# A change to a kernel

A Trainium2 kernel in raw Bass. Each change is traced through the code before it is run; then its result is given, and at the end why.

## The inputs

From the reference program:

~~~python
kernel_name = 'mk_pixart_seq_d4_seqx_r8_1edab1'
~~~

The reference program's inputs, by name, type and shape:

~~~text
x: float32 [16, 128, 128]
cond_1024: float32 [16, 128]
ctx_1024: float32 [16, 77, 128]
mask_BxS2_bf1: bool [16, 77]
mask_SxS_bk0: bool [128, 128]
L0_xcond_adaLN_W: float32 [128, 1152]
L0_xcond_adaLN_b: float32 [1152]
L0_xcond_norm1_w: float32 [128]
L0_xcond_qkv_W: float32 [128, 384]
L0_xcond_attn_out_W: float32 [128, 128]
L0_xcond_normc_w: float32 [128]
L0_xcond_cq_W: float32 [128, 128]
L0_xcond_ck_W: float32 [128, 128]
L0_xcond_cv_W: float32 [128, 128]
L0_xcond_co_W: float32 [128, 128]
L0_xcond_norm2_w: float32 [128]
L0_xcond_mlp_W1: float32 [128, 512]
L0_xcond_mlp_b1: float32 [512]
L0_xcond_mlp_W2: float32 [512, 128]
L0_xcond_mlp_b2: float32 [128]
L1_xcond_Wq: float32 [128, 128]
L1_xcond_bq: float32 [128]
L1_xcond_Wkv: float32 [128, 256]
L1_xcond_bkv: float32 [256]
L1_xcond_Wp: float32 [128, 128]
L1_xcond_bp: float32 [128]
L1_xcond_Wss_q: float32 [128, 256]
L1_xcond_bss_q: float32 [256]
L1_xcond_Wss_kv: float32 [128, 256]
L1_xcond_bss_kv: float32 [256]
L2_xcond_ada_w: float32 [128, 768]
L2_xcond_ada_b: float32 [768]
L2_xcond_qkv_w: float32 [128, 384]
L2_xcond_qkv_b: float32 [384]
L2_xcond_self_o_w: float32 [128, 128]
L2_xcond_self_o_b: float32 [128]
L2_xcond_norm2_g: float32 [128]
L2_xcond_norm2_b: float32 [128]
L2_xcond_q_w: float32 [128, 128]
L2_xcond_q_b: float32 [128]
L2_xcond_kv_w: float32 [128, 256]
L2_xcond_kv_b: float32 [256]
L2_xcond_cross_o_w: float32 [128, 128]
L2_xcond_cross_o_b: float32 [128]
L2_xcond_mlp_w1: float32 [128, 512]
L2_xcond_mlp_b1: float32 [512]
L2_xcond_mlp_w2: float32 [512, 128]
L2_xcond_mlp_b2: float32 [128]
L3_xcond_ln_gamma: float32 [128]
L3_xcond_ln_beta: float32 [128]
L3_xcond_Wq: float32 [128, 128]
L3_xcond_Wk: float32 [128, 128]
L3_xcond_Wv: float32 [128, 128]
L3_xcond_router_W: float32 [384, 3]
L3_xcond_router_b: float32 [3]
L3_xcond_e_w1: float32 [3, 384, 256]
L3_xcond_e_b1: float32 [3, 256]
L3_xcond_e_w2: float32 [3, 256, 128]
L3_xcond_e_b2: float32 [3, 128]
L3_xcond_gate_w1: float32 [384, 128]
L3_xcond_gate_b1: float32 [128]
L3_xcond_gate_w2: float32 [128, 128]
L3_xcond_gate_b2: float32 [128]
L3_xcond_out_w: float32 [128, 128]
L3_xcond_out_b: float32 [128]
~~~

## The kernel

This version passes the check below. Parts that the changes do not touch are left out, as marked.

~~~python
from contextlib import ExitStack
import numpy as np
import concourse.bass as bass
from concourse import mybir
F32 = mybir.dt.float32
BF16 = mybir.dt.bfloat16
U8 = mybir.dt.uint8
ACT = mybir.ActivationFunctionType
ALU = mybir.AluOpType
AX = mybir.AxisListType.X
B, T, D, C = 16, 128, 128, 77
H, HD = 16, 8
GB = 4
NS = B // GB
N = GB * T
NC = GB * C
HALF = T // 2
BIG = 2.0 ** 100
SCALE = float(HD) ** -0.5
S_PARTS = [("ada0", 9), ("ssq", 2), ("sskv", 2), ("ada2", 6), ("e1a", 6), ("g1a", 1)]
W_PARTS = [("qkv0", 3), ("wp1", 1), ("so2", 1), ("co2", 1), ("ck0", 1), ("cv0", 1), ("ao0", 1), ("cq0", 1),
           ("co0", 1), ("wkv1", 2), ("m10", 4), ("m20", 4), ("wq1", 1), ("qkv2", 3), ("q2", 1), ("kv2", 2),
           ("m12", 4), ("m22", 4), ("q3", 1), ("k3", 1), ("v3", 1), ("e1", 12), ("e2", 6), ("g1", 2), ("g2", 1),
           ("ow3", 1)]
NW_FIRST = 8
def block_table(parts):
    at, n = {}, 0
    for name, k in parts:
        at[name] = n
        n += k
    return at, n
S_AT, NSW = block_table(S_PARTS)
W_AT, NW = block_table(W_PARTS)
C_PARTS = [("modb", 21), ("n1", 1), ("nc", 1), ("n2", 1), ("g2", 1), ("b2", 1), ("gam", 1), ("bet", 1),
           ("bq1", 1), ("bk1", 1), ("bv1", 1), ("qb2", 1), ("kb2", 1), ("vb2", 1), ("cq2", 1), ("ck2", 1),
           ("cv2", 1), ("m10", 4), ("m12", 4), ("hmask", 16)]
C_AT, NCOL = block_table(C_PARTS)
T_ANCHOR, T_COND, NT = 18, 25, 26
MODS = ([(S_AT["ada0"] + c, 0) for c in (0, 1, 3, 4, 6, 7)] + [(S_AT["ssq"] + c, 1) for c in (0, 1)]
        + [(S_AT["sskv"] + c, 1) for c in (0, 1)] + [(S_AT["ada2"] + c, 1) for c in (0, 1, 3, 4)]
        + [(S_AT["e1a"] + c, 0) for c in range(6)] + [(S_AT["g1a"], 0)])
NORMS = [(0, 1, "n1"), (2, 3, "nc"), (4, 5, "n2"), (7, 6, None), (9, 8, None), (10, 11, None), None,
         (12, 13, None), None]
GATES = [(S_AT["ada0"] + 2, 0), (S_AT["ada0"] + 5, 0), (S_AT["ada0"] + 8, 0), (S_AT["ada2"] + 2, 1),
         (S_AT["ada2"] + 5, 1)]
NG = len(GATES)
R_M0, R_P1, R_S2, R_C2, R_M2, R_OUT, R_GATE, R_E = 0, 1, 2, 3, 4, 5, 6, 7
NR = 10
FOLDED = [(R_P1, "bv1", "wp1"), (R_S2, "vb2", "so2"), (R_C2, "cv2", "co2")]
NLN, NAT = 9, 5
ATT = [dict(kw=T, q="qkv0", k=1, v=2, bq=None, bk=None, o="ao0", row=None, gate=0),
# ... lines 52 to 55 left out
KBLK = [W_AT["qkv0"] + 1, W_AT["ck0"], W_AT["wkv1"], W_AT["qkv2"] + 1, W_AT["kv2"]]
VBLK = [W_AT["qkv0"] + 2, W_AT["cv0"], W_AT["wkv1"] + 1, W_AT["qkv2"] + 2, W_AT["kv2"] + 1]
X3_PARTS = ["q", "k", "v", "s", "pt", "ev", "lg", "lt"] + [f"h{c}" for c in range(7)] + ["e0", "e1", "e2", "rt", "g", "y"]
ORDER = [(0, 0), (0, 1), (1, 0), (0, 2), (1, 1), (2, 0), (0, 3), (1, 2), (2, 1), (3, 0),
         (1, 3), (2, 2), (3, 1), (4, 0), (2, 3), (3, 2), (4, 1), (3, 3), (4, 2), (4, 3)]
POS = {block: p for p, block in enumerate(ORDER)}
JOBS = len(ORDER) * GB
END = 16 * len(ORDER)
def along(*units):
    return [(share, u) for share, *us in units for u in us]
CHAINS = [
# ... lines 67 to 85 left out
TAILS = [(16 * 14, 16 * 18), (16 * 17, END + 16), (16 * 19, END + 60), (END + 16, END + 76)]
def chain_slots(k, s):
    if k == NAT:
        return TAILS[s]
    end = 16 * POS[k, s] - 6
    if k:
        return 16 * (POS[k - 1, s] + 1), end
    return max(16 * POS[k, s] - 28, 0), end
def values_slot(k, s):
    p = POS[k, s]
    before = [q for (_, s2), q in POS.items() if s2 % 2 == s % 2 and q < p]
    return 16 * (max(before) + 1) if before else 0
# ... lines 98 to 100 left out
        for k, chain in enumerate(CHAINS):
# ... lines 102 to 111 left out
PLACED = placed()
UNITS = [("B", u, 0) for _, u in CHAINS[0]] + [("START", None, None)]
# ... lines 114 to 123 left out
def lin_bank(st, s, job):
    return LIN_AT[(st, s, job)] % 2
def lin_turn(st, s, job):
    return LIN_AT[(st, s, job)] // 2 + 1
def order_of(s, *wanted):
    return [u[0] for kind, u, s2 in UNITS if kind == "B" and s2 == s and u in wanted]
def groups_of(unit):
    return [s for kind, u, s in UNITS if kind == "B" and u == unit]
GATED = ["o0", "o1", "m0", "o3", "m1", "x3"]
LN_ORDER = [[int(st[1:]) for st in order_of(s, *((f"l{k}", "stat") for k in range(NLN)))] for s in range(NS)]
GATED_ORDER = [order_of(s, *((st, "y") for st in GATED)) for s in range(NS)]
GATE_USES = [(u[0], s) for kind, u, s in UNITS if kind == "B" and u[1] == "y" and u[0] in GATED and u[0] != "x3"]
QB_ORDER = [(int(u[0][1:]), s) for kind, u, s in UNITS if kind == "B" and u[0][0] == "p" and u[1] == "q"]
NGB = 4
assert all(groups_of(("x3", part)) == groups_of(("x3", "s")) for part in X3_PARTS)
assert all(groups_of(("p0", part)) == list(range(NS)) for part in "kq")
def norm_turn(k, s):
    return LN_ORDER[s].index(k) + 1
def gated_turn(st, s):
    return GATED_ORDER[s].index(st) + 1
def job_turn(j, part=0, per=1):
    return j * per + part + 1
def job_of(j):
    return ORDER[j // GB] + (j % GB,)
def last_job(k, s):
    return POS[k, s] * GB + GB - 1
def x3_turn(s):
    return groups_of(("x3", "s")).index(s) + 1
def build(nc, x_in, ctx_in, ctxT_in, condT_in, ws_in, w_in, col_in, vcol_in, row_in, rw_in, rb_in, gb_in, mqk_in, mkq_in,
          mc_in, cos_in, sin_in, ident_in, ind_in, onesp_in, out):
    ctx = ExitStack()
    with ctx:
        def sb(name, shape, dt=F32):
            return ctx.enter_context(nc.sbuf_tensor(name, shape, dt))
        def ps(name, shape, dt=F32):
            return ctx.enter_context(nc.psum_tensor(name, shape, dt))
        def sem(name):
            return ctx.enter_context(nc.semaphore(name))
        lin = ps("lin", [128, 2, 512])
        big = ps("big", [128, 4, 512])
        avp = ps("avp", [128, 512])
        mtp = ps("mtp", [128, 1024], BF16)
        W = sb("W", [128, NW, 128])
# ... lines 167 to 176 left out
        ident = sb("ident", [128, 128])
# ... lines 178 to 184 left out
        onesp = sb("onesp", [128, 4, 32])
# ... lines 186 to 194 left out
        xs, ctxs, ctxT, mv, bst, rstd, xn, hT, qT, qb, kT, oT = [], [], [], [], [], [], [], [], [], [], [], []
        for s in range(NS):
# ... lines 197 to 206 left out
            kT.append(sb(f"kT{s}", [128, N]))
            oT.append(sb(f"oT{s}", [128, N]))
        ctx_t = [t[0:C].rearrange("p (b d) -> p b d", b=GB) for t in ctxs]
        ctxh = [t[:, 0:NC] for t in ctxs]
        Vp2 = [sb(f"Vp{i}", [128, GB, H, 32]) for i in range(2)]
        hid2 = [sb(f"hid{i}", [128, 7, N]) for i in range(2)]
        Vp, hid = ([pair[s % 2] for s in range(NS)] for pair in (Vp2, hid2))
        gring = sb("gring", [128, NGB, GB, 128])
        WS = hid[1][:].rearrange("p c n -> p (c n)")[:, 0:NSW * 128].rearrange("p (k d) -> p k d", d=128)
        row, row_left, row_left2 = (hid[0][0:NR, 4, i * D:(i + 1) * D] for i in range(3))
        row_part = sb("row_part", [NR, 3, D], BF16)
        vcol = hid[0][:, 5, 0:3 * NR].rearrange("p (c r) -> p c r", r=NR)
        mx3 = [sb(f"mx3{s}", [128, 4, GB]) for s in range(NS)]
        pr3 = [sb(f"pr3{s}", [128, 3, GB, 3]) for s in range(NS)]
        lgT = [qT[s][0:3, :] for s in range(NS)]
        qm = sb("qm", [128, 2, 4, T])
        kbm = sb("kbm", [128, 2, 4, 128], BF16)
        P = sb("P", [128, H, T])
        gbrow, grow = (P[0:B, i * NG:(i + 1) * NG, :].rearrange("p g d -> p (g d)") for i in range(2))
        mhl = sb("mhl", [128, 128], BF16)
        mT = sb("mT", [128, T], BF16)
        rden = sb("rden", [128, T])
        gdram = nc.dram_tensor("gate_rows", (B, NG * 128), F32, kind="Internal").ap()
        cond_in, consts_in, w_first_in, w_rest_in = (sem(n) for n in ("cond_in", "consts_in", "w_first_in", "w_rest_in"))
        gate_rows_out = sem("gate_rows_out")
        x_in_s = [sem(f"x_loaded{s}") for s in range(NS)]
        ctx_in_s = [sem(f"ctx_loaded{s}") for s in range(NS)]
        g_in = [sem(f"gates_loaded{i}") for i in range(NGB)]
        stored = [sem(f"stored{s}") for s in range(NS)]
        zeroed = sem("zeroed")
        silu_done = sem("silu_done")
        mods_done, modv_done, tab_done = sem("mods_done"), sem("modv_done"), sem("tab_done")
        mask_in = sem("mask_in")
        gates_mm, grow_done = sem("gates_mm"), sem("grow_done")
        setup_dve = sem("setup_dve")
        rows_done, rows_in = sem("rows_done"), sem("rows_in")
        bias_mm = sem("bias_mm")
        lin_full = [sem(f"lin_full{i}") for i in range(2)]
        lin_free = [sem(f"lin_free{i}") for i in range(2)]
        ln_bn, ln_stats, ln_eps, ln_rstd, ln_xn = ([sem(f"{n}{s}") for s in range(NS)] for n in (
            "ln_bn", "ln_stats", "ln_eps", "ln_rstd", "ln_xn"))
        rope_parts, rope_q, rope_k, qb_ready = (sem(n) for n in ("rope_parts", "rope_q", "rope_k", "qb_ready"))
        heads_ready = sem("heads_ready")
        qm_ready, kbm_ready = sem("qm_ready"), sem("kbm_ready")
        s_full, m_ready, mt_full, mt_ready = (sem(n) for n in (
            "s_full", "m_ready", "mt_full", "mt_ready"))
        st_full, st_free, av_full, rden_ready, av_free = (sem(n) for n in (
            "st_full", "st_free", "av_full", "rden_ready", "av_free"))
        x_ready = [sem(f"x_ready{s}") for s in range(NS)]
        x3_max, x3_neg, x3_sum, x3_rec, x3_p = (sem(n) for n in ("x3_max", "x3_neg", "x3_sum", "x3_rec", "x3_p"))
        r3_max, r3_exp, r3_sum, r3_rec, r3_p = (sem(n) for n in ("r3_max", "r3_exp", "r3_sum", "r3_rec", "r3_p"))
        NCOND, NCONST, NREST = 4, 13, 3
        gate_of = {"o0": 0, "o1": 1, "m0": 2, "o3": 3, "m1": 4}
        def wblk(name, k=0, n=1):
            a = W_AT[name] + k
            return W[:, a, :] if n == 1 else W[:, a:a + n, :]
        def c_(name, k=0):
            a = C_AT[name] + k
            return col[:, a:a + 1]
        def hold(eng):
            eng.nop(nofuse=True)
        def lin_ready(eng, st, s, job):
            eng.wait_ge(lin_full[lin_bank(st, s, job)], lin_turn(st, s, job))
        def lin_taken(eng, st, s, job):
            eng.wait_ge(lin_free[lin_bank(st, s, job)], lin_turn(st, s, job) + 1)
            hold(eng)
        def lin_ap(st, s, job, p=128):
            return lin[0:p, lin_bank(st, s, job), :]
        def diag(s, kw):
            v = Vp[s][0:kw]
            return bass.AP(tensor=v.tensor, offset=v.offset, ap=[list(v.ap[0]), [128, 16], [40, 4], [1, 8]])
        def res_ready(eng, st, s):
            before = {"l0": None, "l1": "o0", "l2": "o1", "l3": "m0", "l5": "o2", "l6": "o3", "l7": "o4", "l8": "m1"}[st]
            if before in GATED:
                eng.wait_ge(x_ready[s], gated_turn(before, s))
            elif before:
                lin_taken(eng, before, s, "y")
        block = ctx.enter_context(nc.Block())
        @block.sync
        def _(sp):
# ... lines 287 to 299 left out
            def gates(n):
                st, s = GATE_USES[n]
                g = gate_of[st]
                src = gdram[s * GB:(s + 1) * GB, g * 128:(g + 1) * 128]
                sp.dma_start(gring[:, n % NGB], src.partition_broadcast(128)).then_inc(g_in[n % NGB], 16)
# ... lines 305 to 307 left out
            used = 0
            for kind, u, s in UNITS:
                if kind == "B" and u[1] == "y" and u[0] in GATED:
                    sp.wait_ge(x_ready[s], gated_turn(u[0], s))
                    if u[0] == "x3":
                        sp.dma_start(out[:, s * GB:(s + 1) * GB, :], xs[s][:]).then_inc(stored[s], 16)
                    else:
                        used += 1
                        if used + NGB <= len(GATE_USES):
                            gates(used + NGB - 1)
            for s in range(NS):
                sp.wait_ge(stored[s], 16)
        @block.gpsimd
        def _(pool):
            nc.gpsimd.memset(mhalf[:], -0.5).then_inc(zeroed, 1)
            for i in range(2):
                nc.gpsimd.memset(Vp2[i][:], 0.0).then_inc(zeroed, 1)
            pool.wait_ge(heads_ready, 1)
            pool.wait_ge(zeroed, 3)
            def norm(k, s):
                t = C if k == 4 else 128
                eps = 1e-6 if k in (5, 6, 7) else 1e-5
                pool.wait_ge(ln_stats[s], norm_turn(k, s))
                hold(pool)
                nc.gpsimd.tensor_scalar(rstd[s][0:t, 0, :], mv[s][0:t, :, 1], eps, None, ALU.add).then_inc(ln_eps[s], 1)
                pool.wait_ge(ln_eps[s], norm_turn(k, s))
                nc.gpsimd.tensor_tensor(rstd[s][0:t, 1, :], rstd[s][0:t, 0, :], mhalf[0:t, :],
                                        ALU.pow).then_inc(ln_rstd[s], 1)
            mask = hm4[:].unsqueeze(2)
            def keys(j):
                a, s, b = job_of(j)
                kw = ATT[a]["kw"]
                if a == 0:
                    pool.wait_ge(rope_k, s + 1)
                else:
                    lin_taken(pool, f"p{a}", s, "k")
                if j >= 2:
                    pool.wait_ge(s_full, job_turn(j - 2, 1, 2))
                k = kT[s][:, b * kw:(b + 1) * kw].unsqueeze(1)
                nc.gpsimd.tensor_tensor(kbm[:, j % 2, :, 0:kw], k.broadcast_to([128, 4, kw]),
                                        mask.broadcast_to([128, 4, kw]), ALU.mult).then_inc(kbm_ready, 1)
            def queries(j):
                a, s, b = job_of(j)
                if a == 0:
                    pool.wait_ge(rope_q, s + 1)
                else:
                    lin_taken(pool, f"p{a}", s, "q")
                if j >= 2:
                    pool.wait_ge(st_full, job_turn(j - 2, 1, 2))
                q = qT[s][:, b * T:(b + 1) * T].unsqueeze(1)
                nc.gpsimd.tensor_tensor(qm[:, j % 2], q.broadcast_to([128, 4, T]),
                                        mask.broadcast_to([128, 4, T]), ALU.mult).then_inc(qm_ready, 1)
            for kind, u, s in UNITS:
                if kind == "START":
# ... lines 362 to 371 left out
        def _(act):
            act.wait_ge(cond_in, 16 * NCOND)
            nc.scalar.activation(scondT[:], condT[:], ACT.Silu).then_inc(silu_done, 1)
            act.dma_start(W[:, 0:NW_FIRST, :], w_in[:, 0:NW_FIRST, :]).then_inc(w_first_in, 16)
            for i in range(NREST):
                a, b = (NW_FIRST + (NW - NW_FIRST) * k // NREST for k in (i, i + 1))
                act.dma_start(W[:, a:b, :], w_in[:, a:b, :]).then_inc(w_rest_in, 16)
            act.wait_ge(grow_done, 1)
            act.dma_start(gdram, grow).then_inc(gate_rows_out, 16)
            act.wait_ge(rows_done, 1)
            for i in range(3):
                act.dma_start(rowb[i:i + 1], row_part[:, i, :]).then_inc(rows_in, 16)
            act.wait_ge(consts_in, 16 * NCONST)
            act.wait_ge(tab_done, 1)
            def copy_out(st, s, job, dst, src, bias=None):
                lin_ready(act, st, s, job)
                kw = {} if bias is None else {"bias": bias}
                nc.scalar.activation(dst, src, ACT.Identity, **kw).then_inc(lin_free[lin_bank(st, s, job)], 1)
            def norm(k, s):
                st, t = f"l{k}", (C if k == 4 else 128)
                lin_ready(act, st, s, "t")
                src = lin_ap(st, s, "t")
                dst = ctxh[s] if k == 4 else hT[s][:]
                for b in range(GB):
                    i = nc.scalar.activation(dst[:, b * t:(b + 1) * t], src[:, b * t:(b + 1) * t], ACT.Identity,
                                             bias=tab[:, 2 * k + 1, s * GB + b:s * GB + b + 1],
                                             scale=tab[:, 2 * k, s * GB + b:s * GB + b + 1])
                i.then_inc(lin_free[lin_bank(st, s, "t")], 1)
            def project(a, s, part):
                A, st = ATT[a], f"p{a}"
                if a > 0 and part != "v":
                    dst, n, bias = (qT, N, A["bq"]) if part == "q" else (kT, GB * A["kw"], A["bk"])
                    copy_out(st, s, part, dst[s][:, 0:n], lin_ap(st, s, part)[:, 0:n], c_(bias) if bias else None)
            def exps(j, half):
                a, s, b = job_of(j)
                act.wait_ge(st_full, job_turn(j, half, 2))
                hidden = {} if ATT[a]["kw"] == T else {
                    "bias": maskcol[:, s * GB + b:s * GB + b + 1] if a == 1 else padcol[:]}
                nc.scalar.activation(P[:, 8 * half:8 * half + 8, :],
                                     big[:, 2 * half:2 * half + 2, :].rearrange("p g (h q) -> p (g h) q", h=4),
                                     ACT.Exp, scale=SCALE, **hidden).then_inc(st_free, 1)
            def mlp(k, s, c):
                st = f"m{k}"
                lin_ready(act, st, s, f"h{c}")
                nc.scalar.activation(hid[s][:, c, :], lin_ap(st, s, f"h{c}"), ACT.Gelu_apprx_tanh,
                                     bias=c_("m10" if k == 0 else "m12", c)).then_inc(
                                         lin_free[lin_bank(st, s, f"h{c}")], 1)
            def mixture(s, part):
                st = "x3"
                if part == "k":
                    copy_out(st, s, "k", kT[s][:, 0:NC], lin_ap(st, s, "k")[:, 0:NC])
                elif part == "s":
                    act.wait_ge(x3_neg, x3_turn(s))
                    lin_ready(act, st, s, "s")
                    for b in range(GB):
                        i = nc.scalar.activation(xn[s][:, b, 0:C], lin_ap(st, s, "s")[:, b * C:(b + 1) * C], ACT.Exp,
# ... lines 428 to 433 left out
                elif part == "lt":
                    lin_taken(act, st, s, "lt")
                    nc.scalar.activation(pr3[s][:, 1], pr3[s][:, 0], ACT.Exp).then_inc(r3_exp, 1)
                elif part[0] == "h":
                    c = int(part[1:])
                    lin_ready(act, st, s, part)
                    for b in range(GB):
                        i = nc.scalar.activation(hid[s][:, c, b * T:(b + 1) * T],
# ... lines 442 to 444 left out
                elif part == "rt":
                    copy_out(st, s, "rt", oT[s][:], lin_ap(st, s, "rt"))
                elif part == "g":
                    lin_ready(act, st, s, "g")
                    nc.scalar.activation(hid[s][:, 5, :], lin_ap(st, s, "g"), ACT.Sigmoid).then_inc(
                        lin_free[lin_bank(st, s, "g")], 1)
            for kind, u, s in UNITS:
                if kind == "START":
                    act.wait_ge(gate_rows_out, 16)
                elif kind == "A" and s == 0:
                    exps(u, 0)
                    exps(u, 1)
                elif kind == "B":
                    st, part = u
                    k = int(st[1:])
                    if part == "t":
                        norm(k, s)
                    elif st[0] == "p":
                        project(k, s, part)
                    elif st[0] == "m" and part != "y":
                        mlp(k, s, int(part[1:]))
                    elif st == "x3":
                        mixture(s, part)
        @block.vector
        def _(dve):
            v = nc.vector
            n_setup = [0]
            def chain(i):
                n_setup[0] += 1
                i.then_inc(setup_dve, 1)
                dve.wait_ge(setup_dve, n_setup[0])
            v.memset(rowb[:], 0.0).then_inc(lin_free[0], 1)
            chain(v.memset(mcb[:], 0.0))
            v.memset(rden[:], 0.0).then_inc(lin_free[1], 1)
            v.memset(oneb[:], 1.0)
            chain(v.memset(mhl[:], 0.0))
            v.memset(mT[:], 0.0).then_inc(av_free, 1)
            v.memset(mhl[0:1, 0:1], 0.0).then_inc(st_free, 2)
            dve.wait_ge(consts_in, 16 * NCONST)
            dve.wait_ge(cond_in, 16 * NCOND)
            v.tensor_copy(identb[:], ident[:])
            v.tensor_reduce(hm4[:], col[:, C_AT["hmask"]:C_AT["hmask"] + H].rearrange("p (g h) -> p h g", h=4), AX,
                            ALU.add).then_inc(heads_ready, 1)
            chain(v.tensor_reduce(sel4[:], ident[:].rearrange("p (g c) -> p c g", c=32)[:, 0:4, :], AX, ALU.add))
            v.tensor_scalar(indb[:], sel4[:].unsqueeze(2).broadcast_to([128, 4, 128]), -1.0, None, ALU.mult)
            for dst, src in ((mqk, mqk8), (mkq, mkq8), (mcb[0:1, 0:B * C], mc8)):
                v.tensor_scalar(dst[:], src[:], -1.0, BIG, ALU.add, ALU.mult)
            chain(v.tensor_reduce(padcol[:], ident[:, C:128], AX, ALU.add))
            v.tensor_scalar(padcol[:], padcol[:], -4.0 * BIG, None, ALU.mult).then_inc(mask_in, 1)
            dve.wait_ge(mods_done, 1)
            v.tensor_scalar(maskcol[:], big[:, 3, 0:B], SCALE, padcol[:], ALU.mult, ALU.add)
            chain(v.tensor_tensor(modv[:], big[:, 0, 0:21 * B].rearrange("p (c b) -> p c b", b=B),
                                  col[:, 0:21].unsqueeze(2).broadcast_to([128, 21, B]), ALU.add))
            for k, site in enumerate(NORMS):
                if site is None:
                    for r, nm in enumerate(("g2", "b2") if k == 6 else ("gam", "bet")):
                        v.tensor_copy(tab[:, 2 * k + r, :], c_(nm).broadcast_to([128, B]))
                    continue
                shift, scale, wcol = site
                w = c_(wcol) if wcol else 1.0
                v.tensor_scalar(tab[:, 2 * k, :], modv[:, scale, :], 1.0, w, ALU.add, ALU.mult)
                v.tensor_copy(tab[:, 2 * k + 1, :], modv[:, shift, :])
            v.tensor_copy(tab[:, T_ANCHOR:T_ANCHOR + 7, :], modv[:, 14:21, :])
            chain(v.tensor_copy(tab[:, T_COND, :], condT[:]))
            dve.wait_ge(w_first_in, 16)
            for i in range(2):
                wv = wblk("qkv0", i).rearrange("p (h t j) -> p h t j", t=2, j=4)
                rv = Wrot[:, i, :].rearrange("p (h t j) -> p h t j", t=2, j=4)
                v.tensor_scalar(rv[:, :, 0, :], wv[:, :, 1, :], -1.0, None, ALU.mult)
                i_ = v.tensor_copy(rv[:, :, 1, :], wv[:, :, 0, :])
            i_.then_inc(tab_done, 1)
# ... lines 516 to 544 left out
            def apply(k, s):
                t = C if k == 4 else 128
                src = ctx_t[s] if k == 4 else xs[s]
                dve.wait_ge(ln_stats[s], norm_turn(k, s))
                dve.wait_ge(ln_rstd[s], norm_turn(k, s))
                for b in range(GB):
                    i = v.tensor_scalar((ctx_t if k == 4 else xn)[s][0:t, b, :], src[0:t, b, :], mv[s][0:t, b, 0:1],
                                        rstd[s][0:t, 1, b:b + 1], ALU.subtract, ALU.mult)
                i.then_inc(ln_xn[s], 1)
            def values(a, s):
                st, kw = f"p{a}", ATT[a]["kw"]
                earlier = [p for (_, s2), p in POS.items() if s2 % 2 == s % 2 and p < POS[a, s]]
                if earlier:
                    dve.wait_ge(av_full, job_turn(max(earlier) * GB + GB - 1))
                lin_ready(dve, st, s, "v")
                v.tensor_copy(diag(s, kw), lin_ap(st, s, "v", kw).rearrange(
                    "p (c h d) -> p c h d", h=4, d=8)).then_inc(lin_free[lin_bank(st, s, "v")], 1)
            def project(a, s, part):
# ... lines 563 to 566 left out
                if a == 0:
# ... lines 568 to 570 left out
                    for job, tbl, to in ((part + "a", cosT, dst), (part + "b", sinT, oT)):
                        lin_ready(dve, st, s, job)
                        v.tensor_tensor(to[s][:].rearrange("p (b t) -> p b t", b=GB),
                                        lin_ap(st, s, job).rearrange("p (b t) -> p b t", b=GB),
                                        tbl[:].unsqueeze(1).broadcast_to([128, GB, T]), ALU.mult).then_inc(
                                            lin_free[lin_bank(st, s, job)], 1)
                    lin_taken(dve, st, s, part + "a")
                    lin_taken(dve, st, s, part + "b")
                    v.tensor_tensor(dst[s][:], dst[s][:], oT[s][:], ALU.add).then_inc(done, 1)
                if part == "q":
                    if a == 0:
                        dve.wait_ge(rope_q, s + 1)
                    else:
                        lin_taken(dve, st, s, "q")
                    v.tensor_copy(qb[s][:], qT[s][:]).then_inc(qb_ready, 1)
            def maxima(j, half):
                kw = ATT[job_of(j)[0]]["kw"]
                dve.wait_ge(s_full, job_turn(j, half, 2))
                v.tensor_reduce(mhl[:].rearrange("p (g c) -> p g c", c=32)[:, 2 * half:2 * half + 2, 0:4],
                                big[:, 2 * half:2 * half + 2, 0:4 * kw].rearrange("p g (h k) -> p g h k", h=4), AX,
                                ALU.max).then_inc(m_ready, 1)
            def turned(j):
                dve.wait_ge(mt_full, job_turn(j))
                v.tensor_copy(mT[:], mtp[:, 0:T]).then_inc(mt_ready, 1)
            def normalise(j):
                _, s, b = job_of(j)
                n = job_turn(j)
                dve.wait_ge(av_full, n)
                v.reciprocal(rden[:], avp[:, T:2 * T]).then_inc(rden_ready, 1)
                dve.wait_ge(rden_ready, n)
                v.tensor_tensor(oT[s][:, b * T:(b + 1) * T], avp[:, 0:T], rden[:], ALU.mult).then_inc(av_free, 1)
            def add_result(st, s, gate):
                lin_ready(dve, st, s, "y")
                y = lin_ap(st, s, "y").rearrange("p (b d) -> p b d", b=GB)
                free = lin_free[lin_bank(st, s, "y")]
                if gate is None:
                    v.tensor_tensor(xs[s][:], xs[s][:], y, ALU.add).then_inc(free, 1)
                else:
                    gy = oT[s][:].rearrange("p (b d) -> p b d", b=GB)
                    v.tensor_tensor(gy, y, gate, ALU.mult).then_inc(free, 1)
                    lin_taken(dve, st, s, "y")
                    v.tensor_tensor(xs[s][:], xs[s][:], gy, ALU.add).then_inc(x_ready[s], 1)
            def mixture(s, part):
                st = "x3"
# ... lines 615 to 621 left out
                elif part == "s":
                    lin_ready(dve, st, s, "s")
                    v.tensor_reduce(mx3[s][:, 0, :], lin_ap(st, s, "s")[:, 0:NC].rearrange("p (b c) -> p b c", b=GB), AX,
                                    ALU.max).then_inc(x3_max, 1)
                    dve.wait_ge(x3_max, one)
                    v.tensor_scalar(mx3[s][:, 1, :], mx3[s][:, 0, :], -float(D) ** -0.5, None,
                                    ALU.mult).then_inc(x3_neg, 1)
                elif part == "pt":
                    lin_taken(dve, st, s, "s")
                    v.tensor_reduce(mx3[s][:, 2, :], xn[s][:, :, 0:C], AX, ALU.add).then_inc(x3_sum, 1)
                    dve.wait_ge(x3_sum, one)
                    v.reciprocal(mx3[s][:, 3, :], mx3[s][:, 2, :]).then_inc(x3_rec, 1)
                    dve.wait_ge(x3_rec, one)
                    v.tensor_tensor(xn[s][:, :, 0:C], xn[s][:, :, 0:C],
                                    mx3[s][:, 3, :].unsqueeze(2).broadcast_to([128, GB, C]), ALU.mult).then_inc(x3_p, 1)
                    lin_ready(dve, st, s, "pt")
                    v.tensor_copy(oT[s][0:C, :], lin_ap(st, s, "pt", C)).then_inc(lin_free[lin_bank(st, s, "pt")], 1)
                elif part == "lt":
                    lin_ready(dve, st, s, "lt")
                    lt = lin_ap(st, s, "lt")[:, 0:3 * GB].rearrange("p (b e) -> p b e", e=3)
                    v.tensor_reduce(mx3[s][:, 0, :], lt, AX, ALU.max).then_inc(r3_max, 1)
                    dve.wait_ge(r3_max, one)
                    v.tensor_tensor(pr3[s][:, 0], lt, mx3[s][:, 0, :].unsqueeze(2).broadcast_to([128, GB, 3]),
                                    ALU.subtract).then_inc(lin_free[lin_bank(st, s, "lt")], 1)
                elif part == "h2":
                    dve.wait_ge(r3_exp, one)
                    v.tensor_reduce(mx3[s][:, 1, :], pr3[s][:, 1], AX, ALU.add).then_inc(r3_sum, 1)
                    dve.wait_ge(r3_sum, one)
                    v.reciprocal(mx3[s][:, 2, :], mx3[s][:, 1, :]).then_inc(r3_rec, 1)
                    dve.wait_ge(r3_rec, one)
                    v.tensor_tensor(pr3[s][:, 2], pr3[s][:, 1], mx3[s][:, 2, :].unsqueeze(2).broadcast_to([128, GB, 3]),
                                    ALU.mult).then_inc(r3_p, 1)
                elif part[0] == "e" and part != "ev":
                    e = int(part[1:])
# ... lines 656 to 704 left out
        def _(pe):
            mm = nc.tensor.matmul
            pe.wait_ge(cond_in, 16 * NCOND)
            pe.wait_ge(silu_done, 1)
            for c, (blk, silu) in enumerate(MODS):
                i = mm(big[:, 0, c * B:(c + 1) * B], WS[:, blk, :], (scondT if silu else condT)[:], start=True, stop=True)
            pe.wait_ge(mask_in, 1)
            for b in range(B):
                i = mm(big[:, 3, b:b + 1], mcb[:, b * C:b * C + 128], oneb[:, 0:1], start=True, stop=True)
            i.then_inc(mods_done, 1)
            for c, (blk, silu) in enumerate(GATES):
                dst = big[0:B, 1, c * 128:(c + 1) * 128] if c < 4 else avp[0:B, 0:128]
                i = mm(dst, (scondT if silu else condT)[:], WS[:, blk, :], start=True, stop=True)
            i.then_inc(gates_mm, 1)
            pe.wait_ge(consts_in, 16 * NCONST)
            pe.wait_ge(w_first_in, 16)
            for c, (_, _, wn) in enumerate(FOLDED):
                i = mm(big[0:NR, 2, 0:128], vcol[:, c, :], wblk(wn), start=(c == 0), stop=(c == len(FOLDED) - 1))
            i.then_inc(bias_mm, 1)
            pe.wait_ge(tab_done, 1)
            def take(st, s, job):
                pe.wait_ge(lin_free[lin_bank(st, s, job)], lin_turn(st, s, job))
            def give(st, s, job, i):
                i.then_inc(lin_full[lin_bank(st, s, job)], 1)
            def linear(st, s, job, parts, n, m=128):
                take(st, s, job)
                for c, (w, a) in enumerate(parts):
                    i = mm(lin_ap(st, s, job, m)[:, 0:n], w, a, start=(c == 0), stop=(c == len(parts) - 1))
                give(st, s, job, i)
            def tokens(st, s, job, src, wts, bias=None, t=T):
                take(st, s, job)
                o = lin_ap(st, s, job, t)
                if bias is not None:
                    mm(o.rearrange("p (b d) -> p b d", b=GB), oneb[:, 0:t],
                       rowb[:, bias, :].unsqueeze(1).broadcast_to([128, GB, 128]), start=True, stop=False,
                       skip_group_check=True)
                for b in range(GB):
                    for c, (a, w) in enumerate(zip(src, wts)):
                        i = mm(o[:, b * 128:(b + 1) * 128], a[:, b * t:(b + 1) * t], w,
                               start=(c == 0 and bias is None), stop=(c == len(wts) - 1), skip_group_check=True)
                give(st, s, job, i)
            def norm(k, s):
                st, t = f"l{k}", (C if k == 4 else 128)
                take(st, s, "t")
                pe.wait_ge(ln_xn[s], norm_turn(k, s))
                for b in range(GB):
                    i = nc.tensor.transpose(lin_ap(st, s, "t")[:, b * t:(b + 1) * t],
                                            (ctx_t if k == 4 else xn)[s][0:t, b, :], ident[0:t, 0:t])
                give(st, s, "t", i)
# ... lines 754 to 774 left out
            def scores(j, half):
                a, s, b = job_of(j)
                kw = ATT[a]["kw"]
                if half == 0:
                    if b == 0:
                        pe.wait_ge(qb_ready, QB_ORDER.index((a, s)) + 1)
                    pe.wait_ge(kbm_ready, job_turn(j))
                pe.wait_ge(st_free, job_turn(j, half, 2))
                for g in (2 * half, 2 * half + 1):
                    o = big[:, g, 0:4 * kw].rearrange("p (h k) -> p h k", h=4)
                    if a == 0:
                        mm(o, identb[:], mqk[:].unsqueeze(1).broadcast_to([128, 4, T]), start=True, stop=False)
                    elif a == 1:
                        mm(o, oneb[:, 0:T], mcb[:, (s * GB + b) * C:(s * GB + b + 1) * C].unsqueeze(1).broadcast_to([128, 4, C]),
                           start=True, stop=False)
                for g in (2 * half, 2 * half + 1):
                    r = slice(32 * g, 32 * g + 32)
                    o = big[:, g, 0:4 * kw].rearrange("p (h k) -> p h k", h=4)
                    i = mm(o, qb[s][r, b * T:(b + 1) * T], kbm[r, j % 2, :, 0:kw], start=(a > 1), stop=True)
                i.then_inc(s_full, 1)
            def turn(j):
                pe.wait_ge(m_ready, job_turn(j, 1, 2))
                nc.tensor.transpose(mtp[:, 0:T], mhl[:], identb[:]).then_inc(mt_full, 1)
            def scores_t(j):
                a, s, b = job_of(j)
                kw = ATT[a]["kw"]
                pe.wait_ge(m_ready, job_turn(j, 1, 2))
                if a == 0:
                    for g in range(4):
                        mm(big[:, g, :].rearrange("p (h q) -> p h q", h=4), identb[:],
                           mkq[:].unsqueeze(1).broadcast_to([128, 4, T]), start=True, stop=False, skip_group_check=True)
                pe.wait_ge(qm_ready, job_turn(j))
                for g in range(4):
                    r = slice(32 * g, 32 * g + 32)
                    mm(big[:, g, :].rearrange("p (h q) -> p h q", h=4), kT[s][r, b * kw:b * kw + 128],
                       qm[r, j % 2], start=(a > 0), stop=False, skip_group_check=True)
                pe.wait_ge(mt_ready, job_turn(j))
                for hh in range(4):
                    for g in range(4):
                        r = slice(32 * g, 32 * g + 32)
                        i = mm(big[:, g, hh * T:(hh + 1) * T], indb[r, hh, :], mT[r], start=False, stop=(hh == 3),
                               skip_group_check=True)
                        if hh == 3 and g % 2 == 1:
                            i.then_inc(st_full, 1)
            def av(j, part):
                a, s, b = job_of(j)
                if part == 0:
                    lin_taken(pe, f"p{a}", s, "v")
                    pe.wait_ge(st_free, job_turn(j, 1, 2) + 2)
                    pe.wait_ge(av_free, job_turn(j))
                for hh in range(4):
                    for g in range(4):
                        w = Vp[s][:, b, 4 * g + hh, :] if part == 0 else onesp[:, hh, :]
                        i = mm(avp[32 * g:32 * g + 32, part * T:(part + 1) * T], w, P[:, 4 * g + hh, :],
                               start=(hh == 0), stop=(hh == 3), skip_group_check=True)
                if part == 1:
                    i.then_inc(av_full, 1)
            def outproj(a, s):
                pe.wait_ge(av_free, job_turn(last_job(a, s)) + 1)
                tokens(f"o{a}", s, "y", [oT[s][:]], [wblk(ATT[a]["o"])], ATT[a]["row"])
            def mlp(k, s, part):
                st = f"m{k}"
                w1, w2 = ("m10", "m20") if k == 0 else ("m12", "m22")
                if part != "y":
                    if part == "h0":
                        lin_taken(pe, "l2" if k == 0 else "l7", s, "t")
                    linear(st, s, part, [(wblk(w1, int(part[1:])), hT[s][:])], N)
                    return
                for c in range(4):
                    lin_taken(pe, st, s, f"h{c}")
                tokens(st, s, "y", [hid[s][:, c, :] for c in range(4)], [wblk(w2, c) for c in range(4)],
                       R_M0 if k == 0 else R_M2)
            def mixture(s, part):
                st = "x3"
                h, ev, ct = hT[s][:], kT[s][:], ctxT[s][:].rearrange("p b c -> p (b c)")
                if part == "q":
                    lin_taken(pe, "l8", s, "t")
                    linear(st, s, "q", [(wblk("q3"), h)], N)
                elif part == "k":
# ... lines 854 to 856 left out
                elif part == "s":
                    for job in ("q", "k"):
                        lin_taken(pe, st, s, job)
                    take(st, s, "s")
                    for b in range(GB):
# ... lines 862 to 895 left out
                elif part[0] == "e":
                    e = int(part[1:])
                    for r in range(2):
                        lin_taken(pe, st, s, f"h{2 * e + r}")
                    tokens(st, s, part, [hid[s][:, 2 * e + r, :] for r in range(2)],
                           [wblk("e2", 2 * e + r) for r in range(2)], R_E + e)
                elif part == "rt":
                    lin_taken(pe, st, s, "e2")
                    take(st, s, "rt")
                    for b in range(GB):
                        i = nc.tensor.transpose(lin_ap(st, s, "rt")[:, b * T:(b + 1) * T], xn[s][:, b, :], ident[:])
                    give(st, s, "rt", i)
                elif part == "g":
                    lin_taken(pe, st, s, "h6")
                    tokens(st, s, "g", [hid[s][:, 6, :]], [wblk("g2")], R_GATE)
                elif part == "y":
                    lin_taken(pe, st, s, "rt")
                    tokens(st, s, "y", [oT[s][:]], [wblk("ow3")], R_OUT)
            for kind, u, s in UNITS:
                if kind == "START":
                    pe.wait_ge(rows_done, 1)
                    pe.wait_ge(rows_in, 48)
                    for half in range(2):
                        scores(0, half)
                elif kind == "A":
                    if s == 0:
                        turn(u)
                        scores_t(u)
                    elif s == 3:
                        av(u, 0)
                        av(u, 1)
                    elif u + 1 < JOBS:
                        scores(u + 1, s - 1)
                elif kind == "B":
                    st, part = u
                    k = int(st[1:])
                    if u == ("p1", "k"):
                        pe.wait_ge(ctx_in_s[s], 32)
                        if s == 0:
                            pe.wait_ge(w_rest_in, 16 * NREST)
                    if part == "t":
                        norm(k, s)
                    elif st[0] == "p":
# ... lines 939 to 945 left out
def shape_constants():
# ... lines 947 to 949 left out
    cos = np.tile(np.cos(emb).astype(np.float32).T, (H, 2))
    sin = np.tile(np.sin(emb).astype(np.float32).T, (H, 2))
# ... lines 952 to 954 left out
    onesp = np.zeros((128, 4, 32), np.float32)
    for hh in range(4):
# ... lines 957 to 959 left out
def kernel(**inputs):
# ... lines 961 to 963 left out
    cos, sin, ident, ind, onesp, hmask = shape_constants()
    def blocks(w):
        r, c = w.shape[0] // 128, w.shape[1] // 128
        return w.reshape(r, 128, c, 128).transpose(1, 0, 2, 3).reshape(128, r * c, 128)
    e1, e2 = a["L3_xcond_e_w1"], a["L3_xcond_e_w2"]
    parts = {"ada0": a["L0_xcond_adaLN_W"], "qkv0": a["L0_xcond_qkv_W"], "ao0": a["L0_xcond_attn_out_W"],
             "cq0": a["L0_xcond_cq_W"], "ck0": a["L0_xcond_ck_W"], "cv0": a["L0_xcond_cv_W"],
             "co0": a["L0_xcond_co_W"], "m10": a["L0_xcond_mlp_W1"], "m20": a["L0_xcond_mlp_W2"],
             "wq1": a["L1_xcond_Wq"], "wkv1": a["L1_xcond_Wkv"], "wp1": a["L1_xcond_Wp"],
             "ssq": a["L1_xcond_Wss_q"], "sskv": a["L1_xcond_Wss_kv"], "ada2": a["L2_xcond_ada_w"],
             "qkv2": a["L2_xcond_qkv_w"], "so2": a["L2_xcond_self_o_w"], "q2": a["L2_xcond_q_w"],
# ... lines 975 to 977 left out
    parts = {name: blocks(v) for name, v in parts.items()}
    parts.update(e1=np.concatenate([blocks(e1[e][:256]) for e in range(3)], axis=1),
                 e1a=np.concatenate([blocks(e1[e][256:]) for e in range(3)], axis=1),
                 g1=blocks(a["L3_xcond_gate_w1"][:256]), g1a=blocks(a["L3_xcond_gate_w1"][256:]),
                 e2=np.concatenate([blocks(e2[e]) for e in range(3)], axis=1))
    assert all(parts[name].shape[1] == n for name, n in S_PARTS + W_PARTS)
    ws, w = (np.ascontiguousarray(np.concatenate([parts[name] for name, _ in p], axis=1)) for p in (S_PARTS, W_PARTS))
    def cols(v):
        return v.reshape(-1, 128).T
# ... lines 987 to 1001 left out
    for c, (r, name, _) in enumerate(FOLDED):
# ... lines 1003 to 1017 left out
    for name, arr in arrays:
        ins[f"in_{name}"] = arr
        dt = U8 if arr.dtype == bool else mybir.dt.from_np(arr.dtype)
        args.append(nc.dram_tensor(f"in_{name}", arr.shape, dt, kind="ExternalInput").ap())
    out = nc.dram_tensor("out", (T, B, D), F32, kind="ExternalOutput").ap()
# ... lines 1023 to 1026 left out
~~~

## The check

Each version is built for the chip and then run in the instruction-level simulator with its race detector on. The run must end, and the outputs must be finite and agree with the reference within bounds. A version can fail by a data race, a semaphore race, a deadlock, NaN or inf, wrong values, a read of memory that it has not written, or a refusal by the build. The simulator fills memory that was never written with NaN and refuses most reads of bytes that still belong to an earlier tile.

## Change 1, to the kernel above

~~~diff
--- before.py
+++ after.py
@@ -225,7 +225,11 @@
         gbrow, grow = (P[0:B, i * NG:(i + 1) * NG, :].rearrange("p g d -> p (g d)") for i in range(2))
         mhl = sb("mhl", [128, 128], BF16)
         mT = sb("mT", [128, T], BF16)
+        den = sb("den", [128, T])
         rden = sb("rden", [128, T])
+        rsw = sb("rsw", [128, T])
+        upper = sb("upper", [128, 4])
+        up16 = sb("up16", [128, T])
         gdram = nc.dram_tensor("gate_rows", (B, NG * 128), F32, kind="Internal").ap()
         cond_in, consts_in, w_first_in, w_rest_in = (sem(n) for n in ("cond_in", "consts_in", "w_first_in", "w_rest_in"))
         gate_rows_out = sem("gate_rows_out")
@@ -233,7 +237,7 @@
         ctx_in_s = [sem(f"ctx_loaded{s}") for s in range(NS)]
         g_in = [sem(f"gates_loaded{i}") for i in range(NGB)]
         stored = [sem(f"stored{s}") for s in range(NS)]
-        zeroed = sem("zeroed")
+        zeroed, ones_in = sem("zeroed"), sem("ones_in")
         silu_done = sem("silu_done")
         mods_done, modv_done, tab_done = sem("mods_done"), sem("modv_done"), sem("tab_done")
         mask_in = sem("mask_in")
@@ -250,8 +254,9 @@
         qm_ready, kbm_ready = sem("qm_ready"), sem("kbm_ready")
         s_full, m_ready, mt_full, mt_ready = (sem(n) for n in (
             "s_full", "m_ready", "mt_full", "mt_ready"))
-        st_full, st_free, av_full, rden_ready, av_free = (sem(n) for n in (
-            "st_full", "st_free", "av_full", "rden_ready", "av_free"))
+        st_full, st_free, av_full, av_free, parts_ready, den_mixed, rden_ready, rsw_ready, o_ready = (sem(n) for n in (
+            "st_full", "st_free", "av_full", "av_free", "parts_ready", "den_mixed", "rden_ready", "rsw_ready",
+            "o_ready"))
         x_ready = [sem(f"x_ready{s}") for s in range(NS)]
         x3_max, x3_neg, x3_sum, x3_rec, x3_p = (sem(n) for n in ("x3_max", "x3_neg", "x3_sum", "x3_rec", "x3_p"))
         r3_max, r3_exp, r3_sum, r3_rec, r3_p = (sem(n) for n in ("r3_max", "r3_exp", "r3_sum", "r3_rec", "r3_p"))
@@ -324,6 +329,11 @@
                 nc.gpsimd.memset(Vp2[i][:], 0.0).then_inc(zeroed, 1)
             pool.wait_ge(heads_ready, 1)
             pool.wait_ge(zeroed, 3)
+            for i in range(2):
+                heads = Vp2[i][:].rearrange("p b (g hh) c -> p (b g) hh c", hh=4)
+                for hh in range(4):
+                    c = (8 * hh + 16) % 32
+                    nc.gpsimd.memset(heads[:, :, hh, c:c + 8], 1.0).then_inc(ones_in, 1)
             def norm(k, s):
                 t = C if k == 4 else 128
                 eps = 1e-6 if k in (5, 6, 7) else 1e-5
@@ -410,6 +420,13 @@
                 nc.scalar.activation(P[:, 8 * half:8 * half + 8, :],
                                      big[:, 2 * half:2 * half + 2, :].rearrange("p g (h q) -> p (g h) q", h=4),
                                      ACT.Exp, scale=SCALE, **hidden).then_inc(st_free, 1)
+            def parts(j):
+                _, s, b = job_of(j)
+                act.wait_ge(av_full, job_turn(j))
+                if j > 0:
+                    act.wait_ge(rden_ready, job_turn(j - 1))
+                nc.scalar.activation(den[:], avp[:, T:2 * T], ACT.Identity).then_inc(parts_ready, 1)
+                nc.scalar.activation(oT[s][:, b * T:(b + 1) * T], avp[:, 0:T], ACT.Identity).then_inc(parts_ready, 1)
             def mlp(k, s, c):
                 st = f"m{k}"
                 lin_ready(act, st, s, f"h{c}")
@@ -454,6 +471,8 @@
                 elif kind == "A" and s == 0:
                     exps(u, 0)
                     exps(u, 1)
+                elif kind == "A" and s == 3:
+                    parts(u)
                 elif kind == "B":
                     st, part = u
                     k = int(st[1:])
@@ -489,6 +508,9 @@
             v.tensor_scalar(indb[:], sel4[:].unsqueeze(2).broadcast_to([128, 4, 128]), -1.0, None, ALU.mult)
             for dst, src in ((mqk, mqk8), (mkq, mkq8), (mcb[0:1, 0:B * C], mc8)):
                 v.tensor_scalar(dst[:], src[:], -1.0, BIG, ALU.add, ALU.mult)
+            chain(v.tensor_reduce(upper[:], ident[:].rearrange("p (g c) -> p g c", c=32)[:, :, 16:32], AX, ALU.add))
+            chain(v.tensor_reduce(upper[:, 0:1], upper[:], AX, ALU.add))
+            v.tensor_copy(up16[:], upper[:, 0:1].broadcast_to([128, T]))
             chain(v.tensor_reduce(padcol[:], ident[:, C:128], AX, ALU.add))
             v.tensor_scalar(padcol[:], padcol[:], -4.0 * BIG, None, ALU.mult).then_inc(mask_in, 1)
             dve.wait_ge(mods_done, 1)
@@ -595,10 +617,17 @@
             def normalise(j):
                 _, s, b = job_of(j)
                 n = job_turn(j)
-                dve.wait_ge(av_full, n)
-                v.reciprocal(rden[:], avp[:, T:2 * T]).then_inc(rden_ready, 1)
+                o = oT[s][:, b * T:(b + 1) * T]
+                dve.wait_ge(parts_ready, 2 * n)
+                v.copy_predicated(den[:], up16[:].bitcast(mybir.dt.uint32), avp[:, 0:T]).then_inc(den_mixed, 1)
+                v.copy_predicated(o, up16[:].bitcast(mybir.dt.uint32), avp[:, T:2 * T]).then_inc(av_free, 1)
+                dve.wait_ge(den_mixed, n)
+                v.reciprocal(rden[:], den[:]).then_inc(rden_ready, 1)
                 dve.wait_ge(rden_ready, n)
-                v.tensor_tensor(oT[s][:, b * T:(b + 1) * T], avp[:, 0:T], rden[:], ALU.mult).then_inc(av_free, 1)
+                v.stream_shuffle(rsw[:], rden[:], [(i + 16) % 32 for i in range(32)]).then_inc(rsw_ready, 1)
+                dve.wait_ge(rsw_ready, n)
+                dve.wait_ge(av_free, n + 1)
+                v.tensor_tensor(o, o, rsw[:], ALU.mult).then_inc(o_ready, 1)
             def add_result(st, s, gate):
                 lin_ready(dve, st, s, "y")
                 y = lin_ap(st, s, "y").rearrange("p (b d) -> p b d", b=GB)
@@ -722,6 +751,7 @@
                 i = mm(big[0:NR, 2, 0:128], vcol[:, c, :], wblk(wn), start=(c == 0), stop=(c == len(FOLDED) - 1))
             i.then_inc(bias_mm, 1)
             pe.wait_ge(tab_done, 1)
+            pe.wait_ge(ones_in, 8)
             def take(st, s, job):
                 pe.wait_ge(lin_free[lin_bank(st, s, job)], lin_turn(st, s, job))
             def give(st, s, job, i):
@@ -816,21 +846,19 @@
                                skip_group_check=True)
                         if hh == 3 and g % 2 == 1:
                             i.then_inc(st_full, 1)
-            def av(j, part):
+            def av(j):
                 a, s, b = job_of(j)
-                if part == 0:
-                    lin_taken(pe, f"p{a}", s, "v")
-                    pe.wait_ge(st_free, job_turn(j, 1, 2) + 2)
-                    pe.wait_ge(av_free, job_turn(j))
-                for hh in range(4):
-                    for g in range(4):
-                        w = Vp[s][:, b, 4 * g + hh, :] if part == 0 else onesp[:, hh, :]
-                        i = mm(avp[32 * g:32 * g + 32, part * T:(part + 1) * T], w, P[:, 4 * g + hh, :],
-                               start=(hh == 0), stop=(hh == 3), skip_group_check=True)
-                if part == 1:
-                    i.then_inc(av_full, 1)
+                lin_taken(pe, f"p{a}", s, "v")
+                pe.wait_ge(st_free, job_turn(j, 1, 2) + 2)
+                pe.wait_ge(av_free, job_turn(j))
+                for nb in range(2):
+                    for hh in (2 * nb, 2 * nb + 1):
+                        for g in range(4):
+                            i = mm(avp[32 * g:32 * g + 32, nb * T:(nb + 1) * T], Vp[s][:, b, 4 * g + hh, :],
+                                   P[:, 4 * g + hh, :], start=(hh == 2 * nb), stop=(hh == 2 * nb + 1), skip_group_check=True)
+                i.then_inc(av_full, 1)
             def outproj(a, s):
-                pe.wait_ge(av_free, job_turn(last_job(a, s)) + 1)
+                pe.wait_ge(o_ready, job_turn(last_job(a, s)))
                 tokens(f"o{a}", s, "y", [oT[s][:]], [wblk(ATT[a]["o"])], ATT[a]["row"])
             def mlp(k, s, part):
                 st = f"m{k}"
@@ -922,8 +950,7 @@
                         turn(u)
                         scores_t(u)
                     elif s == 3:
-                        av(u, 0)
-                        av(u, 1)
+                        av(u)
                     elif u + 1 < JOBS:
                         scores(u + 1, s - 1)
                 elif kind == "B":
~~~

### Trace

1. Hunks in order.
 - Buffers: adds `den`, `rsw`, `up16` (512 bytes per partition each) and `upper` (16 bytes).
 - Semaphores: adds `ones_in`, `parts_ready`, `den_mixed`, `rsw_ready`, `o_ready`.
 - Pool: eight memsets of 1.0 into `Vp2`, each incrementing `ones_in`.
 - ScalarE: `parts(j)` copies both halves of `avp` to `den` and an `oT[s]` slice, in slot A with s == 3.
 - VectorE setup: builds `upper` and `up16`.
 - VectorE `normalise`: two predicated copies, reciprocal, shuffle, multiply.
 - TensorE: waits `ones_in` 8; `av(j)` makes one pass over 16 heads instead of two; `outproj` waits `o_ready`.

2. Where do the ones land? `Vp2[i]` is [128, 4, 16, 32], since H = 16. "p b (g hh) c -> p (b g) hh c" merges b (step 512) with g (step 128, count 4), and 4 * 128 = 512, so the merge is exact. For hh = 0, 1, 2, 3, `c = (8 * hh + 16) % 32` gives 16, 24, 0, 8. `diag` has steps [128, 16], [40, 4], [1, 8], so head hh holds values at columns 8hh to 8hh+7: 0, 8, 16, 24. The two column sets are disjoint, so `values` never overwrites a one, and the remaining columns stay zero.

3. Is the ones memset ordered against the zero memset and the readers? Pool runs `pool.wait_ge(zeroed, 3)` first, which covers `mhalf` and both zero fills. Two buffers times four heads make 8 increments, and TensorE has `pe.wait_ge(ones_in, 8)`. Pool's wait for `heads_ready` needs only constants and condition loads on VectorE, nothing after TensorE's new wait. No cycle arises.

4. What does `av` produce? For nb = 0, hh = 0 starts each quadrant g and hh = 1 accumulates. Output rows 32g+0..7 hold head 0 values and 8..15 head 1 values; rows 16..23 hold the sum for head 0 and 24..31 for head 1. For nb = 1, columns T:2T get sums for hh 2 and 3 in rows 0..15, and their values in rows 16..31.
 The start of nb = 1 clears written-bits over the whole bank and quadrant, while nb = 0 shares that bank. The Trainium skill's PSUM page says bits, not data, are cleared; nb = 0 has already stopped, so nothing is lost.

5. Are the halves put together correctly? `den` begins as `avp[:, T:2 * T]`: lower rows are sums of hh 2 and 3. Where `up16` is set it takes `avp[:, 0:T]`, the sums of hh 0 and 1. `o` begins as the left half and its upper rows take the right half, giving values of 0, 1, 2, 3 in rows 0, 8, 16, 24 onward. Row r needs the sum from row (r + 16) % 32: row 0 needs 16 (head 0), row 16 needs 0 (head 2). The list `[(i + 16) % 32 for i in range(32)]` is its own inverse, so the direction of the shuffle does not matter. The layout in `oT` matches the old one.

6. Is the mask right? `ident` viewed as [128, 4, 32], sliced 16:32 and summed along the last axis, gives `upper[p, g]` = 1 only where p lies in quadrant g and p % 32 >= 16. The second reduction gives 1.0 or 0.0, and its input is completed by `chain`. As uint32 those are 0x3F800000 and 0. The `up16` copy has no increment of its own, but the next `chain` on `padcol` waits for a later VectorE instruction, and that queue is strict FIFO. It is written long before `normalise`.

7. Do rows past kw = 77 spoil the sums? The ones exist in all 128 partitions. `exps` gives those rows bias `padcol` or `maskcol`, which contains it, so P is 0 there. Their contribution is 0. Every row of mixed `den` is a positive sum, so the reciprocal meets no zero.

8. Counts for j = 0: `av_free` starts at 1 from the `mT` memset. `av(0)` waits 1. `av_full` becomes 1; `parts(0)` passes and makes `parts_ready` 2; `normalise` waits 2 * 1. The second predicated copy makes `av_free` 2, and the multiply waits n + 1 = 2.
 For j = 40: `av` waits 41, `parts` waits `av_full` 41 and `rden_ready` 40, `normalise` waits 82, `av_free` reaches 42.
 For j = 79: the waits are 80, 80 and 79, 160, and `av_free` ends at 81. `outproj` waits `o_ready` at last_job + 1, which is exactly that job's n. Each counter has one incrementing engine, so no other increment can satisfy a wait.

9. Can two engines meet in the `avp` bank? TensorE finishes before ScalarE reads (`av_full`). VectorE reads only after both ScalarE copies (`parts_ready`, 2n). TensorE's next write waits for `av_free`, incremented by the second predicated copy, behind the first on the same FIFO. That sequence is strict, so no collision occurs.

10. Is `den`, `rden` or `rsw` overwritten early? ScalarE writes `den` for j after `rden_ready` j, meaning the previous reciprocal has read it. `reciprocal` follows the earlier shuffle, whose completion VectorE waited for through `rsw_ready`. The new shuffle overwrites `rsw` read by the previous multiply; `den_mixed` and `rden_ready` for the present job come from instructions behind that multiply in the FIFO and are waited for. Closed.

11. ScalarE now writes `oT`, which VectorE alone wrote here before. Could it hit live data? In a = 0, `oT[s]` is the rope temporary; the adds increment `rope_q` and `rope_k`, which Pool awaits before `qm_ready` and `kbm_ready`, and `av(j)` follows scores that need both. For later attentions, the gated result's use of `oT` precedes the norm feeding the query, as in `res_ready`: l1 after o0, l3 after m0, l6 after o3. Scores need that query, so `av_full` comes after. The earlier `outproj` read precedes its own "y" result, so it lies on the same chain. Which norm feeds which projection lies partly in left-out lines of `project` and `placed`; the printed dependencies show no gap.

12. Deadlock by program order? All engines walk `UNITS`. `parts(u)` sits in the slot of `av(u)`, after `exps(u)` of slot 0. The call of `normalise` is left out, but it already depended on `av(u)`, and `av(u+1)` already depended on it. `parts(u+1)` needs `rden_ready` from that same `normalise(u)`, whose first wait depends on nothing later than slot (u, 3). No new backward edge appears.

13. Operand rules: each predicated copy has one PSUM input, data, with mask and destination in SBUF, within the limit of one PSUM tensor input on VectorE. ScalarE may read PSUM. Pool touches SBUF only. All new tiles start in quadrant 0, so no hang pair of SBUF inputs in different quadrants arises. The mask is a 4-byte integer view of a 4-byte tile. Growth of 1552 bytes is small, and the total cannot be formed from printed lines.

14. Weighing: the arithmetic, the counters and the hand-offs all agree. The riskiest new access is ScalarE's write of the `oT[s]` slice, closed by `act.wait_ge(av_full, job_turn(j))` through the rope and query chain; next is the shared `avp` bank, closed by `dve.wait_ge(parts_ready, 2 * n)`. The remaining doubt is the builder's acceptance of the predicated copy and the shuffle, on which nothing printed speaks against them. The forecast is a pass.

Verdict before the run: it passes the check (chance of passing: 85 in 100).

### Result

The version passed the check. It also gave the right result on a Trainium2 chip.

## Why change 1 passed

A near version failed with a data race:

~~~text
PsumBankConflict: PSUM bank conflict (core 0): DVE READ(avp) and the earlier Activation READ(avp) both use PSUM bank 6, partitions 0-31, and nothing orders them: the earlier instruction is Activation instruction #17 and engine DVE is only synchronized with Activation instructions through #16.
Prior Instruction I-961 : ACT Activation out=[dt.float32@oT0_set:[[512, 128], [1, 128]]] in=[dt.float32@avp_set:[[512, 128], [1, 128]], 0, 1, 0] func=ActivationFunctionType.Identity  update:S[parts_ready]++1
[cut]
~~~

From that version to this one:

~~~diff
--- before.py
+++ after.py
@@ -619,7 +619,6 @@
                 n = job_turn(j)
                 o = oT[s][:, b * T:(b + 1) * T]
-                dve.wait_ge(parts_ready, 2 * n - 1)
+                dve.wait_ge(parts_ready, 2 * n)
                 v.copy_predicated(den[:], up16[:].bitcast(mybir.dt.uint32), avp[:, 0:T]).then_inc(den_mixed, 1)
-                dve.wait_ge(parts_ready, 2 * n)
                 v.copy_predicated(o, up16[:].bitcast(mybir.dt.uint32), avp[:, T:2 * T]).then_inc(av_free, 1)
                 dve.wait_ge(den_mixed, n)
~~~

The easiest place to break is the `avp` bank after `av`. ScalarE's `parts` reads it twice, for `den` and for the `oT[s]` slice. VectorE then reads it in two `copy_predicated` calls. All four only read the bank, but that does not make them safe. The Trainium skill's PSUM page says that two engines on one bank and quadrant collide, ScalarE read against VectorE read included, whatever columns they touch.

Each `parts` adds two to `parts_ready`. The line `dve.wait_ge(parts_ready, 2 * n)`, placed before both predicated copies, therefore means that both ScalarE reads of job j have completed. TensorE's next write waits on `av_free`, which the second predicated copy raises.

The near version waited for `2 * n - 1` before the first predicated copy, so only the `den` read was known to be complete. Its message says that DVE was synchronized through Activation #16, and that #17, an Identity with `out` in `oT0_set` and `in` in `avp_set`, was unordered in bank 6. The DVE read is likely the first `copy_predicated`, since the second already waited for `2 * n`. The bank rule comes from the skill page and the message; the missing order comes from the code. The passing version also gave the right result on a chip; no chip run of the near version is shown.

The trace in hindsight. The forecast was right. Step 9 decided it: "VectorE reads only after both ScalarE copies (`parts_ready`, 2n)" is the order that the near version lacked. The numbers of step 8 recount correctly: 1 and 2 at the first job, 41, 40, 82 and 42 at job 40, and 80, 79, 160 and 81 at job 79. 

Steps 11 and 12 lean on left-out lines, the former for which norm feeds which projection and the latter for where `normalise` is called. The result bears both out for this build. It also settles step 14's open doubt: the build accepts the predicated copy with a PSUM data operand and a bitcast mask, and the stream shuffle too.

To carry over. When an evacuation of PSUM is split between ScalarE and VectorE, check that the second engine's first read waits for the first engine's last read of that bank and quadrant, because by the PSUM page two reads also collide.
